# A change to a kernel

A Trainium2 kernel in raw Bass. Each change is traced through the code before it is run; then its result is given, and at the end why.

## The inputs

From the reference program:

~~~python
kernel_name = 'mk_conv_preact_d2_conv_nchw256_r2_2fc7af'
~~~

The reference program's inputs, by name, type and shape:

~~~text
x: float32 [4, 128, 48, 48]
L0_conv_w_offset: float32 [27, 128, 3, 3]
L0_conv_b_offset: float32 [27]
L0_conv_w_conv: float32 [128, 128, 3, 3]
L0_conv_b_conv: float32 [128]
L0_conv_gamma: float32 [128]
L0_conv_beta: float32 [128]
L1_conv_weight: float32 [128, 128, 3, 3]
L1_conv_bias: float32 [128]
~~~

## The kernel

This version passes the check below. Parts that the changes do not touch are left out, as marked.

~~~python
import concourse.bass as bass
from concourse import mybir
from contextlib import ExitStack
F32 = mybir.dt.float32
I32 = mybir.dt.int32
ALU = mybir.AluOpType
ACT = mybir.ActivationFunctionType
P = 128
B, H, W = 4, 48, 48
HW = H * W
TAPS = 9
PW = W + 2
TILES = 3
CP = TILES * P
ROWS = CP // W
CHUNKS = HW // CP
ALL = B * CHUNKS
GROUP = 4
EPS = 1e-5
SIDE = H + 1
TABLE = SIDE * SIDE
ROUND = 12582912.0
NEWTON = 3
RSTEPS = 4 + 2 * NEWTON
LERPS = 3 * TILES
STEPS = 16
SHORT_STEPS = 13
TILE_ROWS = 3
BY_TILE = (0, ALL - 1)
LERP = 3
def items(c):
    if c in BY_TILE:
        return [(k, (t,)) for t in range(TILES) for k in range(TAPS)]
    return [(k, tuple(range(TILES))) for k in range(TAPS)]
def first_item(c):
    return sum(len(items(i)) for i in range(c))
def tiles_before(c, i):
    return c * TAPS * TILES + sum(len(tiles) for _, tiles in items(c)[:i])
def last_use(c, k, tiles):
    return max(i for i, (tap, ts) in enumerate(items(c)) if tap == k and set(ts) & set(tiles))
def part_count(c):
    return c + (2 if 0 in BY_TILE else 1)
# ... lines 43 to 47 left out
BANDS = 4
BR = H // BANDS
BP = BR * W
HB = BP // 2
HALF = W // 2
INV_EXTRA = (1, 3)
XN_PARTS = 3
BAND_ORDER = (1, 0, 3, 2)
MIX = 4
def build(nc, x_d, tab_d, woff_d, wconv_d, w1_d, boff_d, par_d, grid_d, out_d):
    with ExitStack() as ctx:
        def sb(name, shape, dt=F32):
            return ctx.enter_context(nc.sbuf_tensor(name, shape, dt))
        def ps(name):
            return ctx.enter_context(nc.psum_tensor(name, [P, 512], F32))
        def sem(name):
            return ctx.enter_context(nc.semaphore(name))
        x = sb("x", [P, B * HW])
        o = sb("o", [P, B * HW])
        xn = sb("xn", [P, B * PW, PW])
        g = sb("g", [P, TAPS, TILES, 4, P])
        mixed = g[:].rearrange("p k t q c -> p (k t q c)")[:, 0:MIX * PW * HALF].rearrange("p (m r w) -> p m r w", m=MIX, w=HALF)
        acc = sb("acc", [P, 3, TILES, P])
        cols = sb("cols", [P, 2, CP])
        woff = sb("woff", [P, TAPS, 27])
        wconv = sb("wconv", [P, TAPS, P])
        wcs = sb("wcs", [P, 2, TAPS, P])
        w1 = sb("w1", [P, TAPS, P])
        w1_rows = w1[:].rearrange("p (y x) c -> p y x c", x=3)
        w_mix = sb("w_mix", [P, 9, P])
        w_plus, w_minus, w_outer = (w_mix[:, i:i + 3, :] for i in (0, 3, 6))
        boff = sb("boff", [27, 1])
        params = sb("params", [P, 4])
        grid = sb("grid", [P, CHUNKS, TILES, 18])
# ... lines 82 to 99 left out
        bst = sb("bst", [P, 2 * BANDS, 6])
# ... lines 101 to 109 left out
        eps = sb("eps", [P, 1])
        std = sb("std", [P, 2 * B + 1])
        bna = sb("bna", [P, 4])
        OMT = ps("OMT")
        VU = ps("VU")
        TP = (ps("TP0"), ps("TP1"))
        CO = (ps("CO0"), ps("CO1"))
        PA = (ps("PA0"), ps("PA1"))
        OM, OT, ST = OMT[0:27, 0:CP], OMT[:, CP:CP + 96], OMT[:, 500:502]
        VT, UT = VU[0:9, 0:CP], VU[0:9, CP:CP + P]
        MX = ((OMT, VU, *TP), (*CO, *PA))
        x0a_in, x0b_in, x0c_in = sem("x0a_in"), sem("x0b_in"), sem("x0c_in")
        xr_in = [sem(f"x{b}_in") for b in range(1, B)]
        wo_in = sem("wo_in")
# ... lines 124 to 126 left out
        consts = sem("consts")
        stats_in = sem("stats_in")
# ... lines 129 to 159 left out
        w_mixed = sem("w_mixed")
        relued = sem("relued")
        added = sem("added")
        summed = sem("summed")
        normed = sem("normed")
        mixed0 = sem("mixed0")
        mixed_ready = sem("mixed_ready")
        conv1 = sem("conv1")
        unmixed = sem("unmixed")
        finished = sem("finished")
        stored = sem("stored")
        block = ctx.enter_context(nc.Block())
        def interior(t, row, rows):
            return t[:, row:row + rows, 1:1 + W]
        def scale_of(n):
            return gscale[:, n:n + 1]
        def shift_of(n):
            return gshift[:, n, 8:9]
        def rows_of(t, start, n):
            return t[:, start:start + n].rearrange("p (r w) -> p r w", w=W)
        def co_bank(c, t):
            return CO[(c + t) % 2] if c == ALL - 1 and c in BY_TILE else CO[c % 2]
        def add_band(eng, b, j):
            s = b * HW + j * BP
            return eng.tensor_tensor(x[:, s:s + BP], x[:, s:s + BP], o[:, s:s + BP], ALU.add)
        def mix(eng, b, h, m):
            first, rows = (0, BR + 2) if h == 0 else (h * BR + 2, BR)
            src = xn[:, b * PW + first:b * PW + first + rows, :]
            d0, d2 = src[:, :, 0:W:2], src[:, :, 2:PW:2]
            d1, d3 = src[:, :, 1:W:2], src[:, :, 3:PW:2]
            p, q, op = ((d0, d2, ALU.subtract), (d1, d2, ALU.add), (d2, d1, ALU.subtract), (d1, d3, ALU.subtract))[m]
            return eng.tensor_tensor(mixed[:, m, first:first + rows, :], p, q, op)
        @block.sync
        def _(sp):
            sp.dma_start(x[:, 0:HW // 3], x_d[:, 0, 0:HW // 3]).then_inc(x0a_in, 16)
            sp.dma_start(x[:, 2 * HW // 3:HW], x_d[:, 0, 2 * HW // 3:]).then_inc(x0c_in, 16)
            sp.dma_start(woff[:], woff_d).then_inc(wo_in, 16)
            sp.dma_start(boff[:], boff_d).then_inc(wo_in, 16)
            sp.dma_start(grid[:], grid_d).then_inc(gr_in, 16)
            sp.dma_start(wconv[:], wconv_d).then_inc(wc_in, 16)
            sp.dma_start(params[:], par_d).then_inc(wc_in, 16)
            for b in range(1, B):
                if b > 1:
                    sp.wait_ge(xr_in[b - 2], 16)
                sp.dma_start(x[:, b * HW:(b + 1) * HW], x_d[:, b]).then_inc(xr_in[b - 1], 16)
            sp.dma_start(w1[:], w1_d).then_inc(w1_in, 16)
            for n in range(B * BANDS):
                sp.wait_ge(finished, 2 * n + 2)
                sp.dma_start(out_d[:, n * BP:(n + 1) * BP], x[:, n * BP:(n + 1) * BP]).then_inc(stored, 16)
            sp.wait_ge(stored, 16 * B * BANDS)
        @block.gpsimd
        def _(pl):
            xn4 = xn[:].rearrange("p (b r) w -> p b r w", b=B)
            pl.memset(wz[:], 0.0).then_inc(consts, 1)
            pl.memset(eps[:], EPS).then_inc(consts, 1)
            pl.memset(last_stats[:, 0:1], float(B * HW - P)).then_inc(consts, 1)
            pl.memset(gshift[:], 0.0).then_inc(consts, 1)
            pl.memset(gavg[:], 1.0 / GROUP).then_inc(consts, 1)
            pl.memset(ident[:], 0.0).then_inc(consts, 1)
            gv = gavg[:].rearrange("p (a b) -> p a b", b=GROUP)
            pl.wait_ge(consts, 5)
            pl.affine_select(out=gv, in_=gv, compare_op=ALU.is_ge, fill=0.0, base=0,
                             pattern=[[-GROUP, P // GROUP], [0, GROUP]], channel_multiplier=1).then_inc(consts, 1)
            pl.wait_ge(consts, 7)
            pl.affine_select(out=gv, in_=gv, compare_op=ALU.is_ge, fill=0.0, base=GROUP - 1,
                             pattern=[[GROUP, P // GROUP], [0, GROUP]], channel_multiplier=-1).then_inc(consts, 1)
            pl.affine_select(out=ident[:], in_=ident[:], compare_op=ALU.not_equal, fill=1.0, base=0,
                             pattern=[[-1, P]], channel_multiplier=1).then_inc(consts, 1)
            pl.memset(xn4[:, :, 0:PW:PW - 1, :], 0.0).then_inc(consts, 1)
            pl.memset(xn4[:, :, 1:1 + H, 0:PW:PW - 1], 0.0).then_inc(consts, 1)
            for c in range(ALL):
                pl.wait_ge(idx_ready, 1 if c == 0 else part_count(c))
                for i, (k, tiles) in enumerate(items(c)):
                    if c in BY_TILE and tiles[0]:
                        if c == 0 and tiles[0] == 1 and k == 0:
                            pl.wait_ge(idx_ready, 2)
                        pl.wait_ge(lerped, tiles_before(c, i - TAPS + 1) * LERP)
                    elif c:
                        pl.wait_ge(lerped, tiles_before(c - 1, last_use(c - 1, k, tiles) + 1) * LERP)
                    for t in tiles:
                        pl.indirect_dma_start(
                            out=g[:, k, t].rearrange("p q c -> p (q c)"), out_offset=None, in_=tab_d,
                            in_offset=bass.IndirectOffsetOnAxis(ap=idx[:, c % 2, t, k:k + 1], axis=0),
                        ).then_inc(gathered[k], 16)
            def add(b):
                for j in range(0, BANDS, 2):
                    pl.wait_ge(relued, b * BANDS + (BAND_ORDER.index(j) + 1))
                    add_band(pl, b, j).then_inc(added, 1)
            def mix_band(b, h):
                pl.wait_ge(normed, b * BANDS + (h + 1))
                if b:
                    pl.wait_ge(conv1, MIX * ((b - 1) * BANDS + min(h + 2, BANDS)))
                for m in range(MIX):
                    mix(pl, b, h, m).then_inc(mixed_ready, 1)
            add(0)
            for b in range(B - 1):
                mix_band(b, 1)
                mix_band(b, 2)
                add(b + 1)
                mix_band(b, 3)
                mix_band(b + 1, 0)
            for h in range(1, BANDS):
                mix_band(B - 1, h)
        @block.tensor
        def _(pe):
            def group_mean(n):
                pe.wait_ge(group_terms, 2 * n + 1)
                nc.tensor.matmul(ST[:, 0:1], gavg[:], mv[:, 0:1], start=True, stop=True).then_inc(group_sums, 1)
            def group_var(n):
                pe.wait_ge(group_terms, 2 * n + 2)
                nc.tensor.matmul(ST[:, 1:2], gavg[:], dev[:, 1:2], start=True, stop=True).then_inc(group_sums, 1)
            def shift_sums(b):
                pe.wait_ge(gn_ready, b + 1)
                for k in range(TAPS):
                    last = nc.tensor.matmul(UT, gshift[:, b, 8 - k:17 - k], wconv[:, k, :], start=(k == 0), stop=(k == TAPS - 1))
                last.then_inc(u_summed, 1)
            def warm_up(n):
                for _ in range(n):
                    nc.tensor.matmul(PA[0][:, 0:P], gavg[:], gavg[:], start=True, stop=True)
            def offset_conv(c, taps=range(TAPS), first=0, rows=ROWS):
                row = c // CHUNKS * PW + c % CHUNKS * ROWS + first
                for k in taps:
                    last = nc.tensor.matmul(OM[:, first * W:(first + rows) * W], woff[:, k, :],
                                            xn[:, row + k // 3:row + k // 3 + rows, k % 3:k % 3 + W],
                                            start=(k == 0), stop=(k == TAPS - 1))
                if taps[-1] == TAPS - 1:
                    last.then_inc(om_ready, 1)
# ... lines 287 to 377 left out
            warm_up(12)
            pe.wait_ge(relued, 1)
            warm_up(10)
            def layer1_band(n, h, stats=None):
                if n > 1:
                    pe.wait_ge(finished, 2 * (n - 1))
                for m in range(MIX):
                    if n == 0:
                        pe.wait_ge(mixed0, m + 1)
                    else:
                        pe.wait_ge(mixed_ready, MIX * (n - 1) + m + 1)
                    for ky in range(3):
                        w = (w1_rows[:, ky, 0], w_plus[:, ky], w_minus[:, ky], w1_rows[:, ky, 2])[m]
                        r = h * BR + ky
                        last = nc.tensor.matmul(MX[h % 2][m][:, 0:HB], w, mixed[:, m, r:r + BR, :], start=(ky == 0), stop=(ky == 2))
                    last.then_inc(conv1, 1)
                    if stats is not None and m == 0:
                        group_mean(stats)
                    if stats is not None and m == 2:
                        group_var(stats)
            pe.wait_ge(w_mixed, 4)
            group_mean(B)
            group_var(B)
            for b in range(B):
                for h in range(BANDS):
                    layer1_band(b * BANDS + h, h, b + B + 1 if h == 2 and b + 1 < B else None)
        @block.scalar
        def _(act):
            def norm_xn(b, part):
                first, last = (((0, TILE_ROWS + 1), (TILE_ROWS + 1, ROWS + 1), (ROWS + 1, H)) if b == 0 else ((0, ROWS + 1), (ROWS + 1, H)))[part]
                act.wait_ge(gn_ready, b + 1)
                nc.scalar.activation(interior(xn, b * PW + 1 + first, last - first), rows_of(x, b * HW + first * W, (last - first) * W),
                                     ACT.Identity, scale=scale_of(b), bias=shift_of(b)).then_inc(xn_ready, 1)
            def scale_weights(b):
                act.wait_ge(gn_ready, b + 1)
                act.wait_ge(wc_in, 32)
                if b > 1:
                    act.wait_ge(conved, first_item((b - 1) * CHUNKS))
                nc.scalar.activation(wcs[:, b % 2].rearrange("p k c -> p (k c)"), wconv[:].rearrange("p k c -> p (k c)"),
                                     ACT.Copy, scale=scale_of(b)).then_inc(wcs_ready, 1)
# ... lines 418 to 427 left out
            def deviation_of(n):
                act.wait_ge(group_sums, 2 * n + 2)
                nc.scalar.activation(std[:, n:n + 1], ST[:, 1:2], ACT.Sqrt, bias=eps[:]).then_inc(std_ready, 1)
# ... lines 431 to 451 left out
            def scale_tap(c, i):
# ... lines 453 to 457 left out
                for t in tiles:
                    nc.scalar.activation(PA[s % 2][:, t * P:(t + 1) * P], g[:, k, t, 0, :], ACT.Copy,
                                         scale=wt[:, c % 2, 0, t, k:k + 1]).then_inc(scaled, 1)
            act.dma_start(x[:, HW // 3:2 * HW // 3], x_d[:, 0, HW // 3:2 * HW // 3]).then_inc(x0b_in, 16)
            act.wait_ge(consts, 2)
            nc.scalar.activation(mask[:, 0, 0:1], wz[:, 0, 0:1], ACT.Sqrt, bias=eps[:])
            deviation_of(0)
            act.wait_ge(consts, 11)
            norm_xn(0, 0)
            nc.scalar.activation(mask[:, 2], wz[:, 2], ACT.Sigmoid).then_inc(warm, 1)
            act.wait_ge(wo_in, 32)
            copy_offsets(0, 0, TILE_ROWS * W)
            norm_xn(0, 1)
# ... lines 471 to 514 left out
            def relu(b):
                for j in BAND_ORDER:
                    ob = o[:, b * HW + j * BP:b * HW + (j + 1) * BP]
                    nc.scalar.activation(ob, ob, ACT.Relu, scale=bna[:, 0:1], bias=bna[:, 1:2]).then_inc(relued, 1)
            def normalise(b):
                act.wait_ge(gn_ready, b + B + 1)
                for h in range(BANDS):
                    first, last = (h * BR + 1 if h else 0), min((h + 1) * BR + 1, H)
                    nc.scalar.activation(interior(xn, b * PW + first + 1, last - first), rows_of(x, b * HW + first * W, (last - first) * W),
                                         ACT.Identity, scale=scale_of(b + B), bias=shift_of(b + B)).then_inc(normed, 1)
            act.wait_ge(bn_terms, ALL + 6)
            nc.scalar.activation(std[:, 2 * B:], omv[:, 1:2], ACT.Sqrt, bias=eps[:]).then_inc(std_ready, 1)
            act.wait_ge(bn_ready, 2)
            for b in range(B):
                relu(b)
                deviation_of(b + B)
                normalise(b)
        @block.vector
        def _(dve):
            def rsqrt(n, out, var):
                done = [0]
                def step(ins):
                    done[0] += 1
                    ins.then_inc(rsqrt_step, 1)
                    dve.wait_ge(rsqrt_step, n * RSTEPS + done[0])
                v, y, t, nv = (rq[:, i:i + 1] for i in range(4))
                nc.vector.tensor_scalar(nv, var, EPS, -0.5, ALU.add, ALU.mult).then_inc(rsqrt_step, 1)
                done[0] += 1
                step(nc.vector.tensor_scalar(v, var, EPS, None, ALU.add))
                step(nc.vector.tensor_scalar(t.bitcast(I32), v.bitcast(I32), 1, None, ALU.arith_shift_right))
                step(nc.vector.tensor_scalar(y.bitcast(I32), t.bitcast(I32), -1.0, float(0x5F3759DF), ALU.mult, ALU.add))
                for i in range(NEWTON):
                    step(nc.vector.tensor_scalar(t, y, y, nv, ALU.mult, ALU.mult))
                    step(nc.vector.scalar_tensor_tensor(out if i == NEWTON - 1 else y, t, 1.5, y, ALU.add, ALU.mult))
            stats_done = [0]
            def aggregate(slots):
                dve.wait_ge(stats_in, stats_done[0])
                nc.vector.bn_aggr(mv[:], bst[:, 0:slots].rearrange("p a b -> p (a b)")).then_inc(group_terms, 1)
            def deviation(n):
                dve.wait_ge(group_sums, 2 * n + 1)
                dve.wait_ge(group_terms, 2 * n + 1)
                nc.vector.tensor_tensor(dev[:, 0:1], mv[:, 0:1], ST[:, 0:1], ALU.subtract).then_inc(dev_ready, 1)
                dve.wait_ge(dev_ready, n + 1)
                nc.vector.scalar_tensor_tensor(dev[:, 1:2], dev[:, 0:1], dev[:, 0:1], mv[:, 1:2], ALU.mult, ALU.add).then_inc(group_terms, 1)
# ... lines 559 to 564 left out
            def group_scale_std(n):
                inverse_std(n, scale_of(n))
                nc.vector.scalar_tensor_tensor(shift_of(n), ST[:, 0:1], -1.0, scale_of(n), ALU.mult, ALU.mult).then_inc(gn_ready, 1)
            def group_scale(n, nr):
                dve.wait_ge(group_sums, 2 * n + 2)
                rsqrt(nr, scale_of(n), ST[:, 1:2])
                nc.vector.scalar_tensor_tensor(shift_of(n), ST[:, 0:1], -1.0, scale_of(n), ALU.mult, ALU.mult).then_inc(gn_ready, 1)
# ... lines 572 to 618 left out
            def tile_statistics(t):
                dve.wait_ge(out_copied, ALL + t)
                out = last_stats[:, 3:9] if t == TILES - 1 else ost[:, ALL - 1 + t, :]
                lo = (ALL - 1) * CP + t * P
                nc.vector.bn_stats(out, o[:, lo:lo + P]).then_inc(bn_terms, 1)
# ... lines 624 to 657 left out
            for c in range(ALL):
# ... lines 659 to 661 left out
                for k in range(len(items(c))):
# ... lines 663 to 684 left out
                        group_scale(b, b - 1)
                    if c == ALL - 2 and k == 6:
                        dve.wait_ge(w1_in, 16)
                        nc.vector.tensor_scalar(w_outer, w1_rows[:, :, 0], 0.5, None, ALU.mult).then_inc(w_mixed, 1)
                        dve.wait_ge(w_mixed, 1)
                        nc.vector.scalar_tensor_tensor(w_outer, w1_rows[:, :, 2], 0.5, w_outer, ALU.mult, ALU.add).then_inc(w_mixed, 1)
                        dve.wait_ge(w_mixed, 2)
                        nc.vector.scalar_tensor_tensor(w_plus, w1_rows[:, :, 1], 0.5, w_outer, ALU.mult, ALU.add).then_inc(w_mixed, 1)
                        nc.vector.scalar_tensor_tensor(w_minus, w1_rows[:, :, 1], -0.5, w_outer, ALU.mult, ALU.add).then_inc(w_mixed, 1)
            tile_statistics(TILES - 1)
            dve.wait_ge(bn_terms, ALL + 4 + 1)
            dve.wait_ge(wc_in, 32)
            nc.vector.bn_aggr(omv[:], last_stats[:]).then_inc(bn_terms, 1)
            inverse_std(2 * B, bna[:, 2:3])
            nc.vector.scalar_tensor_tensor(bna[:, 3:4], bna[:, 2:3], -1.0, params[:, 1:2], ALU.mult, ALU.mult).then_inc(bn_terms, 1)
            nc.vector.tensor_tensor(bna[:, 0:1], bna[:, 2:3], params[:, 1:2], ALU.mult).then_inc(bn_ready, 1)
            dve.wait_ge(bn_terms, ALL + 7)
            nc.vector.scalar_tensor_tensor(bna[:, 1:2], omv[:, 0:1], bna[:, 3:4], params[:, 2:3], ALU.mult, ALU.add).then_inc(bn_ready, 1)
            def sums(b):
                def pieces(j):
                    for i in range(2):
                        s = b * HW + j * BP + i * HB
                        nc.vector.bn_stats(bst[:, 2 * j + i, :], x[:, s:s + HB]).then_inc(stats_in, 1)
                for j in range(1, BANDS, 2):
                    dve.wait_ge(relued, b * BANDS + (BAND_ORDER.index(j) + 1))
                    add_band(nc.vector, b, j).then_inc(summed, 1)
                    dve.wait_ge(summed, b * (BANDS // 2) + (j // 2 + 1))
                    pieces(j)
                for j in range(0, BANDS, 2):
                    dve.wait_ge(added, b * (BANDS // 2) + (j // 2 + 1))
                    pieces(j)
                stats_done[0] += 2 * BANDS
                aggregate(2 * BANDS)
            def finish(n, h):
                pairs = x[:, n * BP:(n + 1) * BP].rearrange("p (i two) -> p i two", two=2)
                even, odd = pairs[:, :, 0], pairs[:, :, 1]
                m0, m1, m2, m3 = (t[:, 0:HB] for t in MX[h % 2])
                s = n * 4
                dve.wait_ge(conv1, MIX * n + 2)
                nc.vector.scalar_tensor_tensor(even, m1, params[:, 3:4], even, ALU.add, ALU.add).then_inc(unmixed, 1)
                nc.vector.scalar_tensor_tensor(odd, m1, params[:, 3:4], odd, ALU.add, ALU.add).then_inc(unmixed, 1)
                dve.wait_ge(unmixed, s + 1)
                nc.vector.tensor_tensor(even, even, m0, ALU.add).then_inc(unmixed, 1)
                dve.wait_ge(conv1, MIX * n + 3)
                dve.wait_ge(unmixed, s + 2)
                nc.vector.tensor_tensor(odd, odd, m2, ALU.subtract).then_inc(unmixed, 1)
                dve.wait_ge(unmixed, s + 3)
                nc.vector.tensor_tensor(even, even, m2, ALU.add).then_inc(finished, 1)
                dve.wait_ge(conv1, MIX * n + 4)
                dve.wait_ge(unmixed, s + 4)
                nc.vector.tensor_tensor(odd, odd, m3, ALU.subtract).then_inc(finished, 1)
            sums(0)
            deviation(B)
            group_scale_std(B)
            dve.wait_ge(normed, 1)
            for m in range(MIX):
                mix(nc.vector, 0, 0, m).then_inc(mixed0, 1)
            for b in range(B - 1):
                finish(b * BANDS, 0)
                sums(b + 1)
                finish(b * BANDS + 1, 1)
                deviation(b + B + 1)
                group_scale_std(b + B + 1)
                finish(b * BANDS + 2, 2)
                finish(b * BANDS + 3, 3)
            for h in range(BANDS):
                finish((B - 1) * BANDS + h, h)
def kernel(x, L0_conv_w_offset, L0_conv_b_offset, L0_conv_w_conv, L0_conv_b_conv, L0_conv_gamma, L0_conv_beta,
           L1_conv_weight, L1_conv_bias):
    import numpy as np
# ... lines 755 to 778 left out
    aps = [nc.dram_tensor(name, a.shape, F32, kind="ExternalInput").ap() for name, a in arrays.items()]
    out = nc.dram_tensor("out_dram", (P, B * HW), F32, kind="ExternalOutput").ap()
# ... lines 781 to 785 left out
~~~

## The check

Each version is built for the chip and then run in the instruction-level simulator with its race detector on. The run must end, and the outputs must be finite and agree with the reference within bounds. A version can fail by a data race, a semaphore race, a deadlock, NaN or inf, wrong values, a read of memory that it has not written, or a refusal by the build. The simulator fills memory that was never written with NaN and refuses most reads of bytes that still belong to an earlier tile. The race detector takes semaphore waits and drains, with what follows from them, as order. Queue order serves between TensorE's matmuls and transposes, except in the row-tile case below; on another engine it does not order a compute instruction's write after an earlier compute instruction's read, whatever the distance. It also counts as data races, when nothing orders them, two engines on one PSUM bank and 32-partition quadrant, reads included; two matmuls from different row tiles of one tiling mode into one bank and quadrant; and two Pool instructions in which different Q7 cores both read or both write the same 16 partitions, the cores being counted from each operand's start partition. A wait on an engine's compute instruction covers its earlier compute instructions. Most reads of SBUF or PSUM bytes last written under another tensor's name are refused, padding included.

## Change 1, to the kernel above

~~~diff
--- before.py
+++ after.py
@@ -48,12 +48,24 @@
 BANDS = 4
 BR = H // BANDS
 BP = BR * W
-HB = BP // 2
-HALF = W // 2
+HALVES = 2
 INV_EXTRA = (1, 3)
 XN_PARTS = 3
 BAND_ORDER = (1, 0, 3, 2)
-MIX = 4
+XN_IMAGES = 2
+PS = W + 4
+OUTS = 4
+GROUPS = W // OUTS
+RUN = PS // OUTS
+PLANES = 6
+ORDER = (1, 2, 3, 4, 0, 5)
+TAKES = 12
+UNITS = [(b, h * H // 2, H // 2) for b in range(B) for h in range(HALVES)][:-1] + [(B - 1, H // 2, BR), (B - 1, H // 2 + BR, BR)]
+PIECES = [[(0, BR + 2), (BR + 2, 2 * BR + 2), (2 * BR + 2, PW)]] + [[(0, 2 * BR + 2), (2 * BR + 2, PW)]] * (B - 1)
+def units_before(b):
+    return sum(1 for n in UNITS if n[0] < b)
+def pieces_before(b, i=0):
+    return sum(len(p) for p in PIECES[:b]) + i
 def build(nc, x_d, tab_d, woff_d, wconv_d, w1_d, boff_d, par_d, grid_d, out_d):
     with ExitStack() as ctx:
         def sb(name, shape, dt=F32):
@@ -64,9 +76,14 @@
             return ctx.enter_context(nc.semaphore(name))
         x = sb("x", [P, B * HW])
         o = sb("o", [P, B * HW])
-        xn = sb("xn", [P, B * PW, PW])
+        xn = sb("xn", [P, XN_IMAGES * PW, PS])
+        runs = xn[:].rearrange("p r w -> p (r w)")
         g = sb("g", [P, TAPS, TILES, 4, P])
-        mixed = g[:].rearrange("p k t q c -> p (k t q c)")[:, 0:MIX * PW * HALF].rearrange("p (m r w) -> p m r w", m=MIX, w=HALF)
+        space = g[:].rearrange("p k t q c -> p (k t q c)")
+        size = PLANES * PW * RUN
+        planes = [space[:, i * size:(i + 1) * size].rearrange("p (m r w) -> p m r w", m=PLANES, w=RUN) for i in range(2)]
+        ahead_of, behind, cross = (space[:, 2 * size + i * 2 * PW * RUN:2 * size + (i + 1) * 2 * PW * RUN].rearrange("p (n two) -> p n two", two=2)
+                                   for i in range(3))
         acc = sb("acc", [P, 3, TILES, P])
         cols = sb("cols", [P, 2, CP])
         woff = sb("woff", [P, TAPS, 27])
@@ -75,7 +92,8 @@
         w1 = sb("w1", [P, TAPS, P])
         w1_rows = w1[:].rearrange("p (y x) c -> p y x c", x=3)
         w_mix = sb("w_mix", [P, 9, P])
-        w_plus, w_minus, w_outer = (w_mix[:, i:i + 3, :] for i in (0, 3, 6))
+        w_plus, w_minus, w_double = (w_mix[:, i:i + 3, :] for i in (0, 3, 6))
+        w_of = (w1_rows[:, :, 0], w_plus, w_minus, w_double, w1_rows[:, :, 1], w1_rows[:, :, 2])
         boff = sb("boff", [27, 1])
         params = sb("params", [P, 4])
         grid = sb("grid", [P, CHUNKS, TILES, 18])
@@ -110,6 +128,11 @@
         eps = sb("eps", [P, 1])
         std = sb("std", [P, 2 * B + 1])
         bna = sb("bna", [P, 4])
+        half = H // 2 * GROUPS
+        taken = sb("taken", [P, 2, 2, half])
+        pairs = sb("pairs", [P, 4, half])
+        middle = sb("middle", [P, 2, half, 2])
+        outer = sb("outer", [P, 2, half])
         OMT = ps("OMT")
         VU = ps("VU")
         TP = (ps("TP0"), ps("TP1"))
@@ -117,7 +140,7 @@
         PA = (ps("PA0"), ps("PA1"))
         OM, OT, ST = OMT[0:27, 0:CP], OMT[:, CP:CP + 96], OMT[:, 500:502]
         VT, UT = VU[0:9, 0:CP], VU[0:9, CP:CP + P]
-        MX = ((OMT, VU, *TP), (*CO, *PA))
+        MX = (VU, *TP, *CO, *PA)
         x0a_in, x0b_in, x0c_in = sem("x0a_in"), sem("x0b_in"), sem("x0c_in")
         xr_in = [sem(f"x{b}_in") for b in range(1, B)]
         wo_in = sem("wo_in")
@@ -162,11 +185,14 @@
         added = sem("added")
         summed = sem("summed")
         normed = sem("normed")
-        mixed0 = sem("mixed0")
-        mixed_ready = sem("mixed_ready")
+        diffs = sem("diffs")
+        crossed = sem("crossed")
+        first_two = sem("first_two")
+        last_four = sem("last_four")
         conv1 = sem("conv1")
+        out_taken = sem("out_taken")
         unmixed = sem("unmixed")
-        finished = sem("finished")
+        patched = sem("patched")
         stored = sem("stored")
         block = ctx.enter_context(nc.Block())
         def interior(t, row, rows):
@@ -182,13 +208,29 @@
         def add_band(eng, b, j):
             s = b * HW + j * BP
             return eng.tensor_tensor(x[:, s:s + BP], x[:, s:s + BP], o[:, s:s + BP], ALU.add)
-        def mix(eng, b, h, m):
-            first, rows = (0, BR + 2) if h == 0 else (h * BR + 2, BR)
-            src = xn[:, b * PW + first:b * PW + first + rows, :]
-            d0, d2 = src[:, :, 0:W:2], src[:, :, 2:PW:2]
-            d1, d3 = src[:, :, 1:W:2], src[:, :, 3:PW:2]
-            p, q, op = ((d0, d2, ALU.subtract), (d1, d2, ALU.add), (d2, d1, ALU.subtract), (d1, d3, ALU.subtract))[m]
-            return eng.tensor_tensor(mixed[:, m, first:first + rows, :], p, q, op)
+        def piece(b, i):
+            lo, hi = PIECES[b][i]
+            return slice(lo * RUN, hi * RUN - 1), (b % XN_IMAGES * PW + lo) * PS, (hi - lo) * RUN - 1
+        def pixels(start, n, first, count=2):
+            return runs[:, start + first:start + first + OUTS * n].rearrange("p (n four) -> p n four", four=OUTS)[:, :, 0:count]
+        def plane_of(b, m, n):
+            return planes[b % 2][:, m].rearrange("p r w -> p (r w)")[:, n]
+        def differences(eng, b, i):
+            n, start, count = piece(b, i)
+            eng.tensor_tensor(ahead_of[:, n], pixels(start, count, 4), pixels(start, count, 2), ALU.subtract).then_inc(diffs, 1)
+            eng.tensor_tensor(behind[:, n], pixels(start, count, 0), pixels(start, count, 2), ALU.subtract).then_inc(diffs, 1)
+        def plus_minus(eng, b, i):
+            n, _, _ = piece(b, i)
+            eng.tensor_tensor(plane_of(b, 1, n), cross[:, n, 0], cross[:, n, 1], ALU.add).then_inc(first_two, 1)
+            eng.tensor_tensor(plane_of(b, 2, n), cross[:, n, 1], cross[:, n, 0], ALU.subtract).then_inc(first_two, 1)
+        def unit_pixels(n, k, count=1):
+            b, row, rows = UNITS[n]
+            s = b * HW + row * W
+            four = x[:, s:s + rows * W].rearrange("p (i four) -> p i four", four=OUTS)
+            return four[:, :, k] if count == 1 else four[:, :, k:k + count]
+        def bank(n, i):
+            rows = UNITS[n][2]
+            return MX[(PLANES * n + i) % len(MX)][:, 0:rows * GROUPS]
         @block.sync
         def _(sp):
             sp.dma_start(x[:, 0:HW // 3], x_d[:, 0, 0:HW // 3]).then_inc(x0a_in, 16)
@@ -203,13 +245,15 @@
                     sp.wait_ge(xr_in[b - 2], 16)
                 sp.dma_start(x[:, b * HW:(b + 1) * HW], x_d[:, b]).then_inc(xr_in[b - 1], 16)
             sp.dma_start(w1[:], w1_d).then_inc(w1_in, 16)
-            for n in range(B * BANDS):
-                sp.wait_ge(finished, 2 * n + 2)
-                sp.dma_start(out_d[:, n * BP:(n + 1) * BP], x[:, n * BP:(n + 1) * BP]).then_inc(stored, 16)
-            sp.wait_ge(stored, 16 * B * BANDS)
+            for n, (b, row, rows) in enumerate(UNITS):
+                lo, hi = b * HW + row * W, b * HW + (row + rows) * W
+                sp.wait_ge(unmixed, TAKES * (n + 1))
+                sp.wait_ge(patched, n + 1)
+                sp.dma_start(out_d[:, lo:hi], x[:, lo:hi]).then_inc(stored, 16)
+            sp.wait_ge(stored, 16 * len(UNITS))
         @block.gpsimd
         def _(pl):
-            xn4 = xn[:].rearrange("p (b r) w -> p b r w", b=B)
+            xn4 = xn[:].rearrange("p (b r) w -> p b r w", b=XN_IMAGES)
             pl.memset(wz[:], 0.0).then_inc(consts, 1)
             pl.memset(eps[:], EPS).then_inc(consts, 1)
             pl.memset(last_stats[:, 0:1], float(B * HW - P)).then_inc(consts, 1)
@@ -226,7 +270,8 @@
             pl.affine_select(out=ident[:], in_=ident[:], compare_op=ALU.not_equal, fill=1.0, base=0,
                              pattern=[[-1, P]], channel_multiplier=1).then_inc(consts, 1)
             pl.memset(xn4[:, :, 0:PW:PW - 1, :], 0.0).then_inc(consts, 1)
-            pl.memset(xn4[:, :, 1:1 + H, 0:PW:PW - 1], 0.0).then_inc(consts, 1)
+            pl.memset(xn4[:, :, 1:1 + H, 0:1], 0.0).then_inc(consts, 1)
+            pl.memset(xn4[:, :, 1:1 + H, 1 + W:PS], 0.0).then_inc(consts, 1)
             for c in range(ALL):
                 pl.wait_ge(idx_ready, 1 if c == 0 else part_count(c))
                 for i, (k, tiles) in enumerate(items(c)):
@@ -241,25 +286,45 @@
                             out=g[:, k, t].rearrange("p q c -> p (q c)"), out_offset=None, in_=tab_d,
                             in_offset=bass.IndirectOffsetOnAxis(ap=idx[:, c % 2, t, k:k + 1], axis=0),
                         ).then_inc(gathered[k], 16)
-            def add(b):
-                for j in range(0, BANDS, 2):
+            def add(b, bands):
+                for j in bands:
                     pl.wait_ge(relued, b * BANDS + (BAND_ORDER.index(j) + 1))
                     add_band(pl, b, j).then_inc(added, 1)
-            def mix_band(b, h):
-                pl.wait_ge(normed, b * BANDS + (h + 1))
+            def pixel_differences(b, i):
+                pl.wait_ge(normed, b * BANDS + (PIECES[b][i][1] - 2) // BR)
                 if b:
-                    pl.wait_ge(conv1, MIX * ((b - 1) * BANDS + min(h + 2, BANDS)))
-                for m in range(MIX):
-                    mix(pl, b, h, m).then_inc(mixed_ready, 1)
-            add(0)
-            for b in range(B - 1):
-                mix_band(b, 1)
-                mix_band(b, 2)
-                add(b + 1)
-                mix_band(b, 3)
-                mix_band(b + 1, 0)
-            for h in range(1, BANDS):
-                mix_band(B - 1, h)
+                    pl.wait_ge(last_four, 3 * pieces_before(b))
+                differences(pl, b, i)
+            def first_planes(b, i):
+                pl.wait_ge(crossed, pieces_before(b, i) + 1)
+                if b > 1:
+                    pl.wait_ge(conv1, PLANES * units_before(b - 1))
+                plus_minus(pl, b, i)
+            def add_middle(n):
+                b, row, rows = UNITS[n]
+                pl.wait_ge(unmixed, TAKES * n + 6)
+                pl.tensor_tensor(unit_pixels(n, 1, 2), unit_pixels(n, 1, 2), middle[:, n % 2, 0:rows * GROUPS], ALU.add).then_inc(patched, 1)
+            add(0, (0, 2))
+            add(1, (1, 0, 3))
+            for i in range(len(PIECES[0])):
+                pixel_differences(0, i)
+            first_planes(0, len(PIECES[0]) - 1)
+            for b in range(B):
+                if b + 2 < B:
+                    add(b + 2, BAND_ORDER[0:2])
+                if b:
+                    add_middle(units_before(b) - 1)
+                if b + 2 < B:
+                    add(b + 2, BAND_ORDER[2:4])
+                if b + 1 < B:
+                    pixel_differences(b + 1, 0)
+                    first_planes(b + 1, 0)
+                    pixel_differences(b + 1, 1)
+                add_middle(units_before(b))
+                if b + 1 < B:
+                    first_planes(b + 1, 1)
+            for n in range(units_before(B - 1) + 1, len(UNITS)):
+                add_middle(n)
         @block.tensor
         def _(pe):
             def group_mean(n):
@@ -277,7 +342,7 @@
                 for _ in range(n):
                     nc.tensor.matmul(PA[0][:, 0:P], gavg[:], gavg[:], start=True, stop=True)
             def offset_conv(c, taps=range(TAPS), first=0, rows=ROWS):
-                row = c // CHUNKS * PW + c % CHUNKS * ROWS + first
+                row = c // CHUNKS % XN_IMAGES * PW + c % CHUNKS * ROWS + first
                 for k in taps:
                     last = nc.tensor.matmul(OM[:, first * W:(first + rows) * W], woff[:, k, :],
                                             xn[:, row + k // 3:row + k // 3 + rows, k % 3:k % 3 + W],
@@ -378,35 +443,54 @@
             warm_up(12)
             pe.wait_ge(relued, 1)
             warm_up(10)
-            def layer1_band(n, h, stats=None):
-                if n > 1:
-                    pe.wait_ge(finished, 2 * (n - 1))
-                for m in range(MIX):
-                    if n == 0:
-                        pe.wait_ge(mixed0, m + 1)
-                    else:
-                        pe.wait_ge(mixed_ready, MIX * (n - 1) + m + 1)
-                    for ky in range(3):
-                        w = (w1_rows[:, ky, 0], w_plus[:, ky], w_minus[:, ky], w1_rows[:, ky, 2])[m]
-                        r = h * BR + ky
-                        last = nc.tensor.matmul(MX[h % 2][m][:, 0:HB], w, mixed[:, m, r:r + BR, :], start=(ky == 0), stop=(ky == 2))
-                    last.then_inc(conv1, 1)
-                    if stats is not None and m == 0:
-                        group_mean(stats)
-                    if stats is not None and m == 2:
-                        group_var(stats)
-            pe.wait_ge(w_mixed, 4)
+            def await_plane(b, piece_count, m):
+                done = pieces_before(b) + piece_count
+                if m in (1, 2):
+                    pe.wait_ge(first_two, 2 * (done - 1) + m)
+                else:
+                    pe.wait_ge(last_four, 3 * (done - 1) + {3: 1, 4: 2, 0: 3, 5: 3}[m])
+            def await_bank(p):
+                n, i = divmod(p - len(MX), PLANES)
+                if n < 0:
+                    return
+                if i in (0, 2):
+                    pe.wait_ge(out_taken, 2 * n + i // 2 + 1)
+                else:
+                    pe.wait_ge(unmixed, TAKES * n + {1: 2, 3: 4, 4: 11, 5: 12}[i])
+            def products(n, i, row, rows, piece_count):
+                b, first, _ = UNITS[n]
+                m = ORDER[i]
+                await_plane(b, piece_count, m)
+                out = bank(n, i)[:, (row - first) * GROUPS:(row - first + rows) * GROUPS]
+                for ky in range(3):
+                    last = nc.tensor.matmul(out, w_of[m][:, ky], planes[b % 2][:, m, row + ky:row + ky + rows, 0:GROUPS], start=(ky == 0), stop=(ky == 2))
+                return last
+            pe.wait_ge(w_mixed, 9)
             group_mean(B)
             group_var(B)
-            for b in range(B):
-                for h in range(BANDS):
-                    layer1_band(b * BANDS + h, h, b + B + 1 if h == 2 and b + 1 < B else None)
+            for n, (b, row, rows) in enumerate(UNITS):
+                if n == 0:
+                    for i in range(PLANES):
+                        products(n, i, row, BR, 1)
+                    for i in range(PLANES):
+                        products(n, i, row + BR, BR, 2).then_inc(conv1, 1)
+                        if i == 3:
+                            group_mean(B + 1)
+                    group_var(B + 1)
+                    continue
+                for i in range(PLANES):
+                    await_bank(PLANES * n + i)
+                    products(n, i, row, rows, len(PIECES[b]) if row else len(PIECES[b]) - 1).then_inc(conv1, 1)
+                    if row == 0 and b + 1 < B and i == 1:
+                        group_mean(b + B + 1)
+                    if row == 0 and b + 1 < B and i == 3:
+                        group_var(b + B + 1)
         @block.scalar
         def _(act):
             def norm_xn(b, part):
                 first, last = (((0, TILE_ROWS + 1), (TILE_ROWS + 1, ROWS + 1), (ROWS + 1, H)) if b == 0 else ((0, ROWS + 1), (ROWS + 1, H)))[part]
                 act.wait_ge(gn_ready, b + 1)
-                nc.scalar.activation(interior(xn, b * PW + 1 + first, last - first), rows_of(x, b * HW + first * W, (last - first) * W),
+                nc.scalar.activation(interior(xn, b % XN_IMAGES * PW + 1 + first, last - first), rows_of(x, b * HW + first * W, (last - first) * W),
                                      ACT.Identity, scale=scale_of(b), bias=shift_of(b)).then_inc(xn_ready, 1)
             def scale_weights(b):
                 act.wait_ge(gn_ready, b + 1)
@@ -462,7 +546,7 @@
             act.wait_ge(consts, 2)
             nc.scalar.activation(mask[:, 0, 0:1], wz[:, 0, 0:1], ACT.Sqrt, bias=eps[:])
             deviation_of(0)
-            act.wait_ge(consts, 11)
+            act.wait_ge(consts, 12)
             norm_xn(0, 0)
             nc.scalar.activation(mask[:, 2], wz[:, 2], ACT.Sigmoid).then_inc(warm, 1)
             act.wait_ge(wo_in, 32)
@@ -518,17 +602,38 @@
                     nc.scalar.activation(ob, ob, ACT.Relu, scale=bna[:, 0:1], bias=bna[:, 1:2]).then_inc(relued, 1)
             def normalise(b):
                 act.wait_ge(gn_ready, b + B + 1)
+                if b >= XN_IMAGES:
+                    act.wait_ge(diffs, 2 * pieces_before(b - 1))
+                    act.wait_ge(crossed, pieces_before(b - 1))
                 for h in range(BANDS):
                     first, last = (h * BR + 1 if h else 0), min((h + 1) * BR + 1, H)
-                    nc.scalar.activation(interior(xn, b * PW + first + 1, last - first), rows_of(x, b * HW + first * W, (last - first) * W),
+                    nc.scalar.activation(interior(xn, b % XN_IMAGES * PW + first + 1, last - first), rows_of(x, b * HW + first * W, (last - first) * W),
                                          ACT.Identity, scale=scale_of(b + B), bias=shift_of(b + B)).then_inc(normed, 1)
+            def take_out(n, i):
+                rows = UNITS[n][2]
+                act.wait_ge(conv1, PLANES * n + i + 1)
+                if n > 1:
+                    act.wait_ge(unmixed, TAKES * (n - 2) + 4)
+                out = taken[:, n % 2, i // 2, 0:rows * GROUPS]
+                if i:
+                    nc.scalar.activation(out, bank(n, i), ACT.Copy).then_inc(out_taken, 1)
+                else:
+                    nc.scalar.activation(out, bank(n, i), ACT.Identity, bias=params[:, 3:4]).then_inc(out_taken, 1)
             act.wait_ge(bn_terms, ALL + 6)
             nc.scalar.activation(std[:, 2 * B:], omv[:, 1:2], ACT.Sqrt, bias=eps[:]).then_inc(std_ready, 1)
             act.wait_ge(bn_ready, 2)
-            for b in range(B):
-                relu(b)
-                deviation_of(b + B)
-                normalise(b)
+            relu(0)
+            relu(1)
+            deviation_of(B)
+            normalise(0)
+            for n, (b, row, rows) in enumerate(UNITS):
+                if row == 0 and b + 2 < B:
+                    relu(b + 2)
+                take_out(n, 0)
+                take_out(n, 2)
+                if row == 0 and b + 1 < B:
+                    deviation_of(b + B + 1)
+                    normalise(b + 1)
         @block.vector
         def _(dve):
             def rsqrt(n, out, var):
@@ -685,12 +790,23 @@
                         group_scale(b, b - 1)
                     if c == ALL - 2 and k == 6:
                         dve.wait_ge(w1_in, 16)
-                        nc.vector.tensor_scalar(w_outer, w1_rows[:, :, 0], 0.5, None, ALU.mult).then_inc(w_mixed, 1)
+                        w0, w1_, w2 = (w1_rows[:, :, i] for i in range(3))
+                        nc.vector.tensor_scalar(w_plus, w0, -1.0 / 6, None, ALU.mult).then_inc(w_mixed, 1)
+                        nc.vector.tensor_scalar(w_double, w0, 1.0 / 24, None, ALU.mult).then_inc(w_mixed, 1)
                         dve.wait_ge(w_mixed, 1)
-                        nc.vector.scalar_tensor_tensor(w_outer, w1_rows[:, :, 2], 0.5, w_outer, ALU.mult, ALU.add).then_inc(w_mixed, 1)
+                        nc.vector.scalar_tensor_tensor(w_plus, w2, -1.0 / 6, w_plus, ALU.mult, ALU.add).then_inc(w_mixed, 1)
                         dve.wait_ge(w_mixed, 2)
-                        nc.vector.scalar_tensor_tensor(w_plus, w1_rows[:, :, 1], 0.5, w_outer, ALU.mult, ALU.add).then_inc(w_mixed, 1)
-                        nc.vector.scalar_tensor_tensor(w_minus, w1_rows[:, :, 1], -0.5, w_outer, ALU.mult, ALU.add).then_inc(w_mixed, 1)
+                        nc.vector.scalar_tensor_tensor(w_double, w2, 1.0 / 6, w_double, ALU.mult, ALU.add).then_inc(w_mixed, 1)
+                    if c == ALL - 1 and k == 1:
+                        w0, w1_, w2 = (w1_rows[:, :, i] for i in range(3))
+                        dve.wait_ge(w_mixed, 4)
+                        nc.vector.scalar_tensor_tensor(w_minus, w1_, 1.0 / 6, w_plus, ALU.mult, ALU.add).then_inc(w_mixed, 1)
+                        nc.vector.tensor_scalar(w0, w0, 0.25, None, ALU.mult).then_inc(w_mixed, 1)
+                        dve.wait_ge(w_mixed, 5)
+                        nc.vector.scalar_tensor_tensor(w_plus, w1_, -1.0 / 6, w_plus, ALU.mult, ALU.add).then_inc(w_mixed, 1)
+                        nc.vector.scalar_tensor_tensor(w_double, w1_, 1.0 / 12, w_double, ALU.mult, ALU.add).then_inc(w_mixed, 1)
+                        dve.wait_ge(w_mixed, 8)
+                        nc.vector.scalar_tensor_tensor(w1_, w1_, -1.0 / 6, w_double, ALU.mult, ALU.add).then_inc(w_mixed, 1)
             tile_statistics(TILES - 1)
             dve.wait_ge(bn_terms, ALL + 4 + 1)
             dve.wait_ge(wc_in, 32)
@@ -700,55 +816,102 @@
             nc.vector.tensor_tensor(bna[:, 0:1], bna[:, 2:3], params[:, 1:2], ALU.mult).then_inc(bn_ready, 1)
             dve.wait_ge(bn_terms, ALL + 7)
             nc.vector.scalar_tensor_tensor(bna[:, 1:2], omv[:, 0:1], bna[:, 3:4], params[:, 2:3], ALU.mult, ALU.add).then_inc(bn_ready, 1)
+            def pieces(b, j):
+                for i in range(2):
+                    s = b * HW + j * BP + i * BP // 2
+                    nc.vector.bn_stats(bst[:, 2 * j + i, :], x[:, s:s + BP // 2]).then_inc(stats_in, 1)
+            def add_here(b, j, done):
+                dve.wait_ge(relued, b * BANDS + (BAND_ORDER.index(j) + 1))
+                add_band(nc.vector, b, j).then_inc(summed, 1)
+                dve.wait_ge(summed, done)
             def sums(b):
-                def pieces(j):
-                    for i in range(2):
-                        s = b * HW + j * BP + i * HB
-                        nc.vector.bn_stats(bst[:, 2 * j + i, :], x[:, s:s + HB]).then_inc(stats_in, 1)
-                for j in range(1, BANDS, 2):
-                    dve.wait_ge(relued, b * BANDS + (BAND_ORDER.index(j) + 1))
-                    add_band(nc.vector, b, j).then_inc(summed, 1)
-                    dve.wait_ge(summed, b * (BANDS // 2) + (j // 2 + 1))
-                    pieces(j)
-                for j in range(0, BANDS, 2):
-                    dve.wait_ge(added, b * (BANDS // 2) + (j // 2 + 1))
-                    pieces(j)
+                before = 2 + (BANDS * (b - 1) - 1 if b > 1 else 0)
+                for i, j in enumerate(BAND_ORDER):
+                    if (b, i) != (1, BANDS - 1):
+                        dve.wait_ge(added, before + i + 1)
+                    pieces(b, j)
                 stats_done[0] += 2 * BANDS
                 aggregate(2 * BANDS)
-            def finish(n, h):
-                pairs = x[:, n * BP:(n + 1) * BP].rearrange("p (i two) -> p i two", two=2)
-                even, odd = pairs[:, :, 0], pairs[:, :, 1]
-                m0, m1, m2, m3 = (t[:, 0:HB] for t in MX[h % 2])
-                s = n * 4
-                dve.wait_ge(conv1, MIX * n + 2)
-                nc.vector.scalar_tensor_tensor(even, m1, params[:, 3:4], even, ALU.add, ALU.add).then_inc(unmixed, 1)
-                nc.vector.scalar_tensor_tensor(odd, m1, params[:, 3:4], odd, ALU.add, ALU.add).then_inc(unmixed, 1)
-                dve.wait_ge(unmixed, s + 1)
-                nc.vector.tensor_tensor(even, even, m0, ALU.add).then_inc(unmixed, 1)
-                dve.wait_ge(conv1, MIX * n + 3)
-                dve.wait_ge(unmixed, s + 2)
-                nc.vector.tensor_tensor(odd, odd, m2, ALU.subtract).then_inc(unmixed, 1)
-                dve.wait_ge(unmixed, s + 3)
-                nc.vector.tensor_tensor(even, even, m2, ALU.add).then_inc(finished, 1)
-                dve.wait_ge(conv1, MIX * n + 4)
+            def cross_sums(b, i):
+                n, start, count = piece(b, i)
+                dve.wait_ge(normed, b * BANDS + (PIECES[b][i][1] - 2) // BR)
+                if b:
+                    dve.wait_ge(first_two, 2 * pieces_before(b))
+                nc.vector.scalar_tensor_tensor(cross[:, n], pixels(start, count, 1), -4.0, pixels(start, count, 3), ALU.mult, ALU.add).then_inc(crossed, 1)
+            def other_planes(b, i):
+                n, _, _ = piece(b, i)
+                dve.wait_ge(diffs, 2 * pieces_before(b, i) + 2)
+                if b > 1:
+                    dve.wait_ge(conv1, PLANES * units_before(b - 1))
+                nc.vector.scalar_tensor_tensor(plane_of(b, 3, n), behind[:, n, 1], -2.0, ahead_of[:, n, 0], ALU.mult, ALU.add).then_inc(last_four, 1)
+                nc.vector.scalar_tensor_tensor(plane_of(b, 4, n), behind[:, n, 1], 2.0, ahead_of[:, n, 0], ALU.mult, ALU.add).then_inc(last_four, 1)
+                both = planes[b % 2][:, 0:PLANES:PLANES - 1].rearrange("p m r w -> p (r w) m")[:, n]
+                nc.vector.scalar_tensor_tensor(both, behind[:, n], 4.0, ahead_of[:, n], ALU.mult, ALU.add).then_inc(last_four, 1)
+            def take_sums(n, i):
+                size = UNITS[n][2] * GROUPS
+                dve.wait_ge(out_taken, 2 * n + i // 2 + 1)
+                dve.wait_ge(conv1, PLANES * n + i + 2)
+                first = taken[:, n % 2, i // 2, 0:size]
+                nc.vector.tensor_tensor(pairs[:, i, 0:size], first, bank(n, i + 1), ALU.add).then_inc(unmixed, 1)
+                nc.vector.tensor_tensor(pairs[:, i + 1, 0:size], first, bank(n, i + 1), ALU.subtract).then_inc(unmixed, 1)
+            def finish(n):
+                b, row, rows = UNITS[n]
+                size = rows * GROUPS
+                s = TAKES * n
+                plus, minus, plus2, minus2 = (pairs[:, i, 0:size] for i in range(4))
                 dve.wait_ge(unmixed, s + 4)
-                nc.vector.tensor_tensor(odd, odd, m3, ALU.subtract).then_inc(finished, 1)
-            sums(0)
+                if n > 1:
+                    dve.wait_ge(patched, n - 1)
+                nc.vector.scalar_tensor_tensor(middle[:, n % 2, 0:size, 0], minus2, 2.0, minus, ALU.mult, ALU.add).then_inc(unmixed, 1)
+                nc.vector.scalar_tensor_tensor(middle[:, n % 2, 0:size, 1], plus2, 4.0, plus, ALU.mult, ALU.add).then_inc(unmixed, 1)
+                nc.vector.scalar_tensor_tensor(outer[:, 1, 0:size], minus2, 8.0, minus, ALU.mult, ALU.add).then_inc(unmixed, 1)
+                nc.vector.tensor_tensor(outer[:, 0, 0:size], plus, plus2, ALU.add).then_inc(unmixed, 1)
+                x0, x3 = unit_pixels(n, 0), unit_pixels(n, 3)
+                dve.wait_ge(unmixed, s + 7)
+                nc.vector.tensor_tensor(x3, x3, outer[:, 1, 0:size], ALU.add).then_inc(unmixed, 1)
+                dve.wait_ge(unmixed, s + 8)
+                nc.vector.tensor_tensor(x0, x0, outer[:, 0, 0:size], ALU.add).then_inc(unmixed, 1)
+                dve.wait_ge(conv1, PLANES * n + 5)
+                dve.wait_ge(unmixed, s + 10)
+                nc.vector.tensor_tensor(x0, x0, bank(n, 4), ALU.add).then_inc(unmixed, 1)
+                dve.wait_ge(conv1, PLANES * n + 6)
+                nc.vector.tensor_tensor(x3, x3, bank(n, 5), ALU.add).then_inc(unmixed, 1)
+            for i, j in enumerate((1, 3)):
+                add_here(0, j, i + 1)
+                pieces(0, j)
+            for i, j in enumerate((0, 2)):
+                dve.wait_ge(added, i + 1)
+                pieces(0, j)
+            stats_done[0] += 2 * BANDS
+            aggregate(2 * BANDS)
             deviation(B)
             group_scale_std(B)
-            dve.wait_ge(normed, 1)
-            for m in range(MIX):
-                mix(nc.vector, 0, 0, m).then_inc(mixed0, 1)
-            for b in range(B - 1):
-                finish(b * BANDS, 0)
-                sums(b + 1)
-                finish(b * BANDS + 1, 1)
-                deviation(b + B + 1)
-                group_scale_std(b + B + 1)
-                finish(b * BANDS + 2, 2)
-                finish(b * BANDS + 3, 3)
-            for h in range(BANDS):
-                finish((B - 1) * BANDS + h, h)
+            for i in range(len(PIECES[0])):
+                cross_sums(0, i)
+                if i + 1 < len(PIECES[0]):
+                    dve.wait_ge(crossed, i + 1)
+                    plus_minus(nc.vector, 0, i)
+                other_planes(0, i)
+            add_here(1, BAND_ORDER[-1], 3)
+            sums(1)
+            for b in range(B):
+                for n in range(units_before(b), units_before(b + 1)):
+                    first = n == units_before(b)
+                    take_sums(n, 0)
+                    if first and b + 1 < B:
+                        deviation(b + B + 1)
+                    take_sums(n, 2)
+                    if first and b + 1 < B:
+                        group_scale_std(b + B + 1)
+                    if not first and b + 1 < B:
+                        other_planes(b + 1, 1)
+                    finish(n)
+                    if first and b + 1 < B:
+                        cross_sums(b + 1, 0)
+                        cross_sums(b + 1, 1)
+                        other_planes(b + 1, 0)
+                if b + 2 < B:
+                    sums(b + 2)
 def kernel(x, L0_conv_w_offset, L0_conv_b_offset, L0_conv_w_conv, L0_conv_b_conv, L0_conv_gamma, L0_conv_beta,
            L1_conv_weight, L1_conv_bias):
     import numpy as np
~~~

### Trace

1. Hunks, in order.
 - Constants: MIX, HB and HALF go. XN_IMAGES=2, PS=52, RUN=13, GROUPS=12, PLANES=6, TAKES=12, UNITS and PIECES come.
 - `xn` becomes [P,100,52]. `g` is viewed as two plane sets plus `ahead_of`, `behind`, `cross`.
 - `w_of` holds six weight sets. `taken`, `pairs`, `middle`, `outer` are new. `MX` is seven banks without OMT.
 - Semaphores `diffs, crossed, first_two, last_four, out_taken, patched` are added, three removed.
 - SP stores 9 units. Pool has one more memset, differences, planes 1 and 2, and middle pixels. PE runs six products per unit. ACT takes two banks per unit. DVE does weights, sums, planes and finish.

2. Space. `xn` falls from 40000 to 20800 bytes. The new tensors take 4608+4608+4608+2304=16128, so the total shrinks. In `g`, 2·3900+3·1300=11700 floats fit in 13824. Operands read together on DVE all start at partition 0, at most one is in PSUM, and Pool touches none.

3. Is the algebra right?
 - Inputs: `ahead_of`=(d4-d2, d5-d3), `behind`=(d0-d2, d1-d3), `cross`=(d3-4d1, d4-4d2). Planes 0 and 5 are 4·behind+ahead, planes 3 and 4 are ∓2(d1-d3)+(d4-d2), and 1 and 2 are the sum and difference of cross. These are the six F(4,3) input forms.
 - Weights: `w_plus`=-(w0+w1+w2)/6, `w_minus`=(-w0+w1-w2)/6, `w_double`=w0/24+w1/12+w2/6, `w1_`=w_double-w1/6, w0/4, w2. They match.
 - Outputs, with ORDER (1,2,3,4,0,5): x0 gets plus+plus2+m0, x1 minus+2minus2, x2 plus+4plus2, x3 minus+8minus2+m5. The bias enters once through `take_out(n,0)`.

4. Weight updates in place. Increments: 1 w_plus, 2 w_double, 3 and 4 their w2 terms (after waits 1 and 2), 5 w_minus, 6 w0 (after wait 4, covering the reads of w0), 7 w_plus and 8 w_double (after wait 5), 9 w1_ (after wait 8, covering reads 5, 7, 8). PE waits for 9. Item 1 exists in the 27-item last chunk.

5. Bounds of pixels. Piece (0,0) has lo=0, hi=14, count=181. With first=4 it ends at 4+724=728=14·52, exactly the piece. The thirteenth group is junk, and matmuls read columns 0:12. Waits on `normed` are 1, 2, 4 for image 0 and 2, 4 for others. Band 0 fills padded rows to 13, two bands to 25, four to 48, and the rest are zero rows. Columns 0 and 49 to 51 are zero by the memsets, and `consts` now reaches 12, which ACT awaits.

6. Units against pieces. Unit 0 first half reads rows 0..13 (one piece), second half rows 12..25 (two). Unit 1 reads 24..49 (three). For b≥1 the row-0 unit reads 0..25 with piece (0,26). The second needs both. `await_plane` gives, for unit 2, plane 1: 2·3+1=7. The split bank in unit 0 uses disjoint columns, and the first half's groups are closed before the second half's start clears the bits.

7. Can `first_two`, incremented by two engines, be raced? DVE gives 1..4 for pieces 0 and 1. Pool gives 5 and 6 after `crossed`≥3, whose increment follows `plus_minus(nc.vector, 0, 1)` on DVE, so the wait covers it. All later increments are Pool's. The others each have one incrementing engine: `diffs` Pool, `last_four` and `crossed` DVE, `patched` Pool, `unmixed` DVE.

8. Bank reuse, 7 banks. p=6 is a fresh bank. p=7 waits out_taken 1, p=8 unmixed 2, p=9 out_taken 2, p=10 unmixed 4, p=11 unmixed 11, p=12 unmixed 12. In unit n the unmixed order is pairs 1..4, middle 5 and 6, outer 7 and 8, x3 9, x0 10, bank 4 11, bank 5 12, so each wait names the last reader. The Trainium skill's PSUM page makes even two readers of one bank and quadrant collide; ACT reads banks i=0,2 and DVE 1,3,4,5, never one bank of a unit together. ST stays in OMT, outside `MX`: `group_var` waits for the deviation that read column 0, and the next mean waits for an aggregate issued after the scale.

9. Reuse of SBUF.
 - `taken[n%2]`: waits unmixed 12(n-2)+4.
 - `middle[n%2]`: `patched` n-1, so unit n-2 was consumed.
 - `pairs` and `outer`: read by increments 5..10, covered by the wait on s+10.
 - Planes b≥2: conv1 12 for b=2, 24 for b=3, covering both units of b-2.
 - `cross`: first_two 6 before image 1. `ahead_of` and `behind`: last_four 9.
 - `xn` in layer 1: normalise(2) waits diffs 6 and crossed 3, normalise(3) 10 and 5. These are all readers of b-2.

10. x. `finish` of unit 2 writes image rows 0..23. Its cross sums awaited two normalised bands, which read rows 0..24, and band 2 reads from 25. Pool adds pixels 1 and 2 while DVE writes 0 and 3: disjoint bytes. The store awaits both `unmixed` 12(n+1) and `patched` n+1.

11. Adds. Pool gives added 1,2 (image 0), 3,4,5 (image 1), 6..9, 10..13. `sums(1)` waits 3,4,5 and skips the band DVE added under summed 3. `sums(2)` starts from 5 and `sums(3)` from 9. bst and mv are rewritten only after waits on group_terms and std_ready (the latter through `inverse_std`, partly left out).

12. Deadlock.
 - First trip: take_sums(0,0) needs conv1 2 and out_taken 1, deviation(5) needs group_mean after i=3, group_var follows the deviation, ACT finishes two takes first, then normalise(1). Pool's differences for image 1 need last_four 9, which is already given. DVE's other_planes(1,0) needs diffs 8, given before Pool blocks on add_middle(0), which needs finish(0), already issued.
 - Middle, unit 2: finish waits patched 1. cross_sums(2,0) needs first_two 10, from Pool's planes (1,1), behind add_middle(0) only. other_planes(2,0) needs diffs 12; Pool passes add_middle(1) with unmixed 18, earlier on DVE.
 - Last: finish(7) waits patched 6, add_middle(5), after planes (3,1), whose cross sum ran in unit 4. finish(8) needs 7, add_middle(6). No cycle.

13. Layer 0 with two images: `norm_xn(2)` overwrites image 0, read by `offset_conv` of chunks 0..5. It waits on gn_ready only. ACT copies each chunk's offsets, so any norm issued after the last copy for image b-2 is ordered by that copy's wait. The calls and `copy_offsets` are left out, so this is not fully closed. Removed names in left-out lines are equally unseen.

14. Weighing: no printed line fails. The riskiest new access is that rewrite of `xn` in layer 0, closed by the unseen issue order on ACT. Among printed ones it is the shared `first_two`, closed by `pl.wait_ge(crossed, pieces_before(b, i) + 1)`. The forecast is a pass, with a data race on `xn` as the alternative.

Verdict before the run: it passes the check (chance of passing: 84 in 100).

### Result

The version passed the check.

## Why change 1 passed

A near version failed with a data race:

~~~text
RaceCondition: Single-core race (core 0)
READ(xn) without proper synchronization with prior op WRITE(xn) which is Activation instruction #1034, but this READ is only synchronized with Activation instructions through #1033.
Prior Instruction I-7319 : ACT Activation out=[dt.float32@xn_set+729:[[5252, 128], [52, 12], [1, 48]]] in=[dt.float32@x_set+624:[[9216, 128], [1, 576]], dt.float32@gshift_set+76:[[136, 128], [1, 1]], dt.float32@gscale_set+4:[[8, 128], [1, 1]], 0] func=ActivationFunctionType.Identity  update:S[normed]++1
[cut]
~~~

From that version to this one:

~~~diff
--- before.py
+++ after.py
@@ -77,5 +77,5 @@
         x = sb("x", [P, B * HW])
         o = sb("o", [P, B * HW])
-        xn = sb("xn", [P, XN_IMAGES * PW + 1, PS])
+        xn = sb("xn", [P, XN_IMAGES * PW, PS])
         runs = xn[:].rearrange("p r w -> p (r w)")
         g = sb("g", [P, TAPS, TILES, 4, P])
@@ -211,5 +211,5 @@
         def piece(b, i):
             lo, hi = PIECES[b][i]
-            return slice(lo * RUN, hi * RUN), (b % XN_IMAGES * PW + lo) * PS, (hi - lo) * RUN
+            return slice(lo * RUN, hi * RUN - 1), (b % XN_IMAGES * PW + lo) * PS, (hi - lo) * RUN - 1
         def pixels(start, n, first, count=2):
             return runs[:, start + first:start + first + OUTS * n].rearrange("p (n four) -> p n four", four=OUTS)[:, :, 0:count]
@@ -254,5 +254,5 @@
         @block.gpsimd
         def _(pl):
-            xn4 = xn[:, 0:XN_IMAGES * PW].rearrange("p (b r) w -> p b r w", b=XN_IMAGES)
+            xn4 = xn[:].rearrange("p (b r) w -> p b r w", b=XN_IMAGES)
             pl.memset(wz[:], 0.0).then_inc(consts, 1)
             pl.memset(eps[:], EPS).then_inc(consts, 1)
@@ -273,5 +273,4 @@
             pl.memset(xn4[:, :, 1:1 + H, 0:1], 0.0).then_inc(consts, 1)
             pl.memset(xn4[:, :, 1:1 + H, 1 + W:PS], 0.0).then_inc(consts, 1)
-            pl.memset(xn[:, XN_IMAGES * PW:, :], 0.0).then_inc(consts, 1)
             for c in range(ALL):
                 pl.wait_ge(idx_ready, 1 if c == 0 else part_count(c))
@@ -548,5 +547,5 @@
             nc.scalar.activation(mask[:, 0, 0:1], wz[:, 0, 0:1], ACT.Sqrt, bias=eps[:])
             deviation_of(0)
-            act.wait_ge(consts, 13)
+            act.wait_ge(consts, 12)
             norm_xn(0, 0)
             nc.scalar.activation(mask[:, 2], wz[:, 2], ACT.Sigmoid).then_inc(warm, 1)
~~~

The easiest place to break is the end of a piece. With `(hi - lo) * RUN - 1`, piece (0,0) has 181 groups. `pixels(start, count, 4)` then slices up to 4 + 724 = 728 = 14·52, and its last pair is columns 48 and 49 of row 13. That stays inside the rows covered by the wait for `normed` 1, since band 0 fills rows 1 to 13 and row 0 is zero. The dropped group would fill column 12 of the piece's last plane row, and the matmuls read only `0:GROUPS`.

The near version used 182 groups, so the last pair was elements 728 and 729. The message's write starts at `xn_set+729`, 12 rows of 48, from `x_set+624` = 13·48: band 1 of image 0, starting at row 14, column 1. The read is synchronised only through #1033, the instruction before it. The reader is not printed. It is likely Pool's `ahead_of` difference of piece (0,0), because offset 4 alone reaches 729; DVE's cross sum at offset 3 would end at 728.

The deciding rule is the message's: a read needs synchronization, here a wait, that covers the exact prior write. The code's `normed` wait covers one band there.

On a chip. No chip run of this version is shown, and a pass in the simulator leaves that open.

The trace in hindsight. The forecast was right. Step 5 decided it: count 181, end 728, with the `normed` wait of 1 covering rows to 13. Step 12 is false in "behind add_middle(0) only": `first_planes(1, 1)` also waits `crossed` ≥ 3+1+1 = 5, and follows the differences and first planes of image 1 on Pool. DVE has issued both cross sums of image 1 by then, so no cycle arises. Step 13 rested on left-out ACT lines, and the part of step 11 on `inverse_std` rested on left-out DVE lines; the pass settles both for the simulator only.

To carry over. When a strided view is flattened across rows and read at a shifted start, compute the last element touched by the largest shift and compare it with the rows that the wait for that piece covers.
